# Retiming the attention step schedule: Q projections four slots earlier, with the PV products and the softmax-sum, reciprocal and normalise steps moved later

A Trainium2 kernel in raw Bass, reviewed for correctness before it was run.

## The reference

~~~python
import numpy as np
import jax
import jax.numpy as jnp
def _softmax(x, axis=-1):
    return jax.nn.softmax(x, axis=axis)
def _gelu(x):
    return jax.nn.gelu(x, approximate=True)
def _silu(x):
    return jax.nn.silu(x)
def _sigmoid(x):
    return jax.nn.sigmoid(x)
def _layernorm(x, axis=-1, eps=1e-05):
    m = jnp.mean(x, axis=axis, keepdims=True)
    v = jnp.var(x, axis=axis, keepdims=True)
    return (x - m) / jnp.sqrt(v + eps)
def _scatter_add(tgt, idx, src, axis=0):
    return tgt.at[idx].add(src)
def _segment_sum(src, seg, n):
    return jax.ops.segment_sum(src, seg, n)
kernel_name = 'mk_seq_preln_d1_jaxref_r8_549cf1'
def setup_inputs(seed: int=0):
    np.random.seed(seed)
    _w = jnp.asarray
    def _L0_attn_setup():
        import jax, jax.numpy as jnp
        import numpy as np
        EPS = 1e-05
        HEADS = 16
        DIM_HEAD = 64
        SCALE = DIM_HEAD ** (-0.5)
        def _layernorm(x, g, b):
            mu = jnp.mean(x, axis=-1, keepdims=True)
            var = jnp.var(x, axis=-1, keepdims=True)
            return (x - mu) * jax.lax.rsqrt(var + EPS) * g + b
        key = jax.random.key(seed)
        ks = jax.random.split(key, 4)
        b, n, dim = (2, 256, 128)
        inner = HEADS * DIM_HEAD
        x = jax.random.normal(ks[0], (b, n, dim), dtype=jnp.float32)
        Wq = jax.random.normal(ks[1], (dim, inner), dtype=jnp.float32) * dim ** (-0.5)
        Wkv = jax.random.normal(ks[2], (dim, 2 * DIM_HEAD), dtype=jnp.float32) * dim ** (-0.5)
        Wo = jax.random.normal(ks[3], (inner, dim), dtype=jnp.float32) * inner ** (-0.5)
        return {'x': x, 'ln1_g': jnp.ones((dim,), jnp.float32), 'ln1_b': jnp.zeros((dim,), jnp.float32), 'Wq': Wq, 'Wkv': Wkv, 'Wo': Wo, 'ln2_g': jnp.ones((dim,), jnp.float32), 'ln2_b': jnp.zeros((dim,), jnp.float32)}
    _L0_attn_in = _L0_attn_setup()
    def _L0_ffn_setup():
        import jax, jax.numpy as jnp
        import numpy as np
        H = 128
        F = 512
        E = 8
        TOP_K = 2
        B, S = (1, 256)
        key = jax.random.key(seed)
        k0, k1, k2, k3 = jax.random.split(key, 4)
        hidden_states = jax.random.normal(k0, (B, S, H), dtype=jnp.float32)
        gate_w = jax.random.normal(k1, (E, H), dtype=jnp.float32) * 0.02
        gate_up_w = jax.random.normal(k2, (E, 2 * F, H), dtype=jnp.float32) * 0.02
        down_w = jax.random.normal(k3, (E, H, F), dtype=jnp.float32) * 0.02
        return {'hidden_states': hidden_states, 'gate_w': gate_w, 'gate_up_w': gate_up_w, 'down_w': down_w}
    _L0_ffn_in = _L0_ffn_setup()
    _d = {'L0_attn_x': _L0_attn_in['x'], 'L0_attn_ln1_g': _L0_attn_in['ln1_g'], 'L0_attn_ln1_b': _L0_attn_in['ln1_b'], 'L0_attn_Wq': _L0_attn_in['Wq'], 'L0_attn_Wkv': _L0_attn_in['Wkv'], 'L0_attn_Wo': _L0_attn_in['Wo'], 'L0_attn_ln2_g': _L0_attn_in['ln2_g'], 'L0_attn_ln2_b': _L0_attn_in['ln2_b'], 'L0_ffn_gate_w': _L0_ffn_in['gate_w'], 'L0_ffn_gate_up_w': _L0_ffn_in['gate_up_w'], 'L0_ffn_down_w': _L0_ffn_in['down_w']}
    _x0 = _d['L0_attn_x']
    _d['L0_attn_x'] = jax.random.normal(jax.random.fold_in(jax.random.key(seed), 1), (4, 512, 128), dtype=_x0.dtype)
    del _x0
    return _d
def reference(L0_attn_x, L0_attn_ln1_g, L0_attn_ln1_b, L0_attn_Wq, L0_attn_Wkv, L0_attn_Wo, L0_attn_ln2_g, L0_attn_ln2_b, L0_ffn_gate_w, L0_ffn_gate_up_w, L0_ffn_down_w):
    def _L0_attn_ref(x, ln1_g, ln1_b, Wq, Wkv, Wo, ln2_g, ln2_b):
        import jax, jax.numpy as jnp
        import numpy as np
        EPS = 1e-05
        HEADS = 16
        DIM_HEAD = 64
        SCALE = DIM_HEAD ** (-0.5)
        def _layernorm(x, g, b):
            mu = jnp.mean(x, axis=-1, keepdims=True)
            var = jnp.var(x, axis=-1, keepdims=True)
            return (x - mu) * jax.lax.rsqrt(var + EPS) * g + b
        b, n, dim = x.shape
        xn = _layernorm(x, ln1_g, ln1_b)
        q = xn @ Wq
        kv = xn @ Wkv
        k, v = jnp.split(kv, 2, axis=-1)
        q = q.reshape(b, n, HEADS, DIM_HEAD).transpose(0, 2, 1, 3) * SCALE
        sim = jnp.einsum('bhid,bjd->bhij', q, k)
        attn = jax.nn.softmax(sim.astype(jnp.float32), axis=-1).astype(x.dtype)
        out = jnp.einsum('bhij,bjd->bhid', attn, v)
        out = out.transpose(0, 2, 1, 3).reshape(b, n, HEADS * DIM_HEAD)
        return _layernorm(out @ Wo, ln2_g, ln2_b)
    def _L0_ffn_ref(hidden_states, gate_w, gate_up_w, down_w):
        import jax, jax.numpy as jnp
        import numpy as np
        H = 128
        F = 512
        E = 8
        TOP_K = 2
        B, S = (1, 256)
        b, s, h = hidden_states.shape
        x = hidden_states.reshape(-1, h)
        router_logits = x @ gate_w.T
        probs = jax.nn.softmax(router_logits.astype(jnp.float32), axis=-1)
        topw, sel = jax.lax.top_k(probs, TOP_K)
        topw = topw / jnp.sum(topw, axis=-1, keepdims=True)
        topw = topw.astype(x.dtype)
        combine = jnp.sum(jax.nn.one_hot(sel, E, dtype=x.dtype) * topw[..., None], axis=1)
        gu = jnp.einsum('th,efh->etf', x, gate_up_w)
        gate, up = (gu[..., :F], gu[..., F:])
        hact = up * jax.nn.gelu(gate, approximate=False)
        expert_out = jnp.einsum('etf,ehf->eth', hact, down_w)
        out = jnp.einsum('eth,te->th', expert_out, combine)
        return out.reshape(b, s, h)
    x = L0_attn_x
    x = x + _L0_attn_ref(_layernorm(x, axis=-1), L0_attn_ln1_g, L0_attn_ln1_b, L0_attn_Wq, L0_attn_Wkv, L0_attn_Wo, L0_attn_ln2_g, L0_attn_ln2_b)
    x = x + _L0_ffn_ref(_layernorm(x, axis=-1), L0_ffn_gate_w, L0_ffn_gate_up_w, L0_ffn_down_w)
    return x
_drawn_inputs = setup_inputs
def setup_inputs(seed=0):
    import zlib
    import numpy as np
    out = dict(_drawn_inputs(seed))
    spreads = {'L0_attn_ln1_g': (1.0, 0.2),
     'L0_attn_ln1_b': (0.0, 0.1),
     'L0_attn_ln2_g': (1.0, 0.2),
     'L0_attn_ln2_b': (0.0, 0.1)}
    factors = {'L0_ffn_gate_w': 8.0, 'L0_ffn_gate_up_w': 8.0, 'L0_ffn_down_w': 8.0}
    for name, (base, spread) in spreads.items():
        noise = np.random.default_rng([zlib.crc32(name.encode()), seed]).standard_normal(out[name].shape)
        drawn = base * np.exp(spread * noise) if base else spread * noise
        out[name] = jnp.asarray(drawn.astype(out[name].dtype))
    for name, factor in factors.items():
        out[name] = (out[name] * factor).astype(out[name].dtype)
    return out
~~~

## The kernel before

This version passed the check below.

Parts that the change does not touch are left out, as marked.

~~~python
from contextlib import ExitStack
import concourse.bass as bass
from concourse import mybir
F32 = mybir.dt.float32
F32R = mybir.dt.float32r
U32 = mybir.dt.uint32
ALU = mybir.AluOpType
ACT = mybir.ActivationFunctionType
AX_X = mybir.AxisListType.X
P = 128
HEADS = 16
DH = 64
EPS = 1e-5
UH = 8
UP = UH // 2
JT = 4
TOP_K = 2
Q_SLOTS = 10
SUM_SLOTS = 6
RAW_SLOTS = 5
SPREAD = 32
LOW_ROW = 32
def attention_schedule(units):
    slots, lead = UH * JT, MAX_LEAD
    placed = []
    def place(slot, order, kind, u, a):
        placed.append((slot, order, (kind, u, a)))
    for n, kind in enumerate(IN_STEPS):
        place(FIRST_V_AT if kind in ("V", "VC") else -1000 + n, 4, kind, 0, 0)
        for b in range(1, units // 2):
            place(2 * slots * (b - 1) + IN_AT[n] + (LATER if b == 1 else 0), 4, kind, b, 0)
    for b in range(units // 2 - 1):
        at, lag = (AFTER_AT, 2) if b < units // 2 - 2 else (LATE_AFTER_AT, 0.25)
        for n, kind in enumerate(AFTER_STEPS):
            place(2 * slots * (b + 1) + at[n], 4, kind, b, 0)
        for n in range(TOP_K * JT if b < units // 2 - 2 else EARLY_SENDS):
            place(2 * slots * (b + 1) + at[AFTER_STEPS.index("PLACE")] + lag * n, 4.5, "SEND", b, n)
    for pair in range(units * UP):
        u, p = divmod(pair, UP)
        if pair < 4:
            at = (-30, -11, *FIRST_Q_AT)[pair]
            place(at, 3, "Q", u, p)
            place(at + 1, 3, "QHI", u, p)
            place(-8 if pair == 1 else at + 1, 4, "QLO", u, p)
        else:
            for n, kind in enumerate(("Q", "QHI", "QLO")):
                place(8 * pair - 25, 1.5 + 0.1 * n, kind, u, p)
        for jt in range(JT):
            place(8 * pair + PV_AT[jt], 2, "PV", u, p * JT + jt)
        place(8 * pair + PV_AT[-1] + 1, 1, "RAW", u, p)
    for n in range(units * slots):
        u, a = divmod(n, slots)
        place(n, 0, "EXP", u, a)
        place(n - 15 if n < 12 else (n - 12) // 2 if n < 32 else n - 16 - lead, 1, "MAX", u, a)
    for n, (head, _) in enumerate(shifts(units)):
        place(FIRST_SHIFT_AT[n] if n < 2 else JT * head - lead + 1, 3, "SHIFT", n, 0)
    for u in range(units):
        after = slots * (u + 1)
        if u < units - 1:
            place(after + SUM_AT[0], 2.5, "SUM", u, 0)
            place(after + SUM_AT[1], 2.5, "SUM", u, 1)
            for n, kind in enumerate(RECIP_STEPS):
                place(after + RECIP_AT[n], 5, kind, u, 0)
            for c in range(UP):
                place(after + NORM_AT[c], 1.5, "NORM", u, c)
                place(after + NORM_AT[c] + OUT_LAG, 5, "OUT", u, c)
        else:
            for c, at in enumerate(LAST_SUM_AT):
                place(after + at, 6, "SUM", u, c)
            for n, (kind, a) in enumerate(LAST_STEPS):
                place(after + LAST_SUM_AT[1] + 1, 9 + n, kind, u, a)
    return [step for _, _, step in sorted(placed, key=lambda entry: entry[:2])]
MAX_LEAD = 6
IN_STEPS = ("STAT0", "APPLY0", "XT", "XL", "K", "KL", "V", "VC")
IN_AT = (5, 13, 17, 17, 21, 22, 25, 26)
AFTER_AT = (29, 30, 33, 45, 51, 52, 54, 54, 55, 57, 58, 60, 61, 63, 65, 67, 69, 84, 88, 92, 95)
LATE_AFTER_AT = (29, 30, 33, 40, 45, 47, 48, 48, 49, 50, 52, 53, 54, 54.5, 55, 55, 56, 58, 59, 60, 61)
PV_AT = (7, 7, 11, 11)
NORM_AT = (15, 19, 21, 23)
OUT_LAG = 4
RECIP_STEPS = ("SUMS", "SPREAD", "RECIP", "GATHER")
RECIP_AT = (8, 8, 10, 10)
SUM_AT = (-5, 7)
LAST_SUM_AT = (-5, 4)
LAST_STEPS = (("SUMS", 0), ("SPREAD", 0), ("RECIP", 0), ("GATHER", 0), ("NORM", 0), ("NORM", 1), ("OUT", 0),
              ("NORM", 2), ("OUT", 1), ("NORM", 3), ("OUT", 2), ("OUT", 3))
FIRST_Q_AT = (-3, 3)
FIRST_SHIFT_AT = (-7.5, 2)
FIRST_V_AT = 5
LATER = 8
VECTOR_HEADS = (7,)
WQ_PAIRS = (0, 1, 2, 4, 8)
BUSY = {"start": 20, "K": 8, "MAX": 5, "V": 3, "rows": 1}
def shifts(units):
    return [(0, 2), (2, 2)] + [(head, 4) for head in range(4, units * UH, 4)]
EXPERTS = 8
SLOT = P
ROW = P + 2
NOWHERE = 1 << 20
LIST_TILES = (9, 8)
FIRST_TILES = sum(LIST_TILES)
RAW_TILES = 6
EARLY_ROWS = 2
OPEN = 3
EARLY_SENDS = 0
AFTER_STEPS = ("YT", "YSTAT", "YADD", "XSTAT", "XNORM", "X3T", "LOGIT", "CHOOSE0", "CHOOSE1", "CHOOSE2",
               "CHOOSE3", "CHOOSE4", "CHOOSE5", "CHOOSE6", "CHOOSE7", "RANK", "PLACE", "LIST0", "LIST1", "LIST2", "LIST3")
def kernel_body(nc, x, ln1_g, ln1_b, wq, wkv, wo, ln2_g, ln2_b, gate_wT, gate_upT, downT,
                              eye, head_rows, sum_rows, low_parts, lower, out):
    NB, S, D = x.shape
    T = NB * S
    TPB = S // P
    E = gate_wT.shape[1]
    F = gate_upT.shape[2] // 2
    FC = F // P
    UNITS = NB * HEADS // UH
    PAIRS = HEADS // 2
    SCALE = float(DH) ** -0.5
    assert D == P and S == 4 * P and JT == TPB and UNITS == 2 * NB
    x_t = x.rearrange("b (p t) d -> b p t d", t=TPB)
    out_t = out.rearrange("b (p t) d -> b p t d", t=TPB)
    sorted_rows = nc.dram_tensor("sorted_rows", [(E + 1) * T, ROW], F32).ap()
    parts = nc.dram_tensor("parts", [TOP_K * T, P], F32).ap()
    NT = (TOP_K * T + E * (SLOT - 1)) // SLOT
    REST = NT - FIRST_TILES
    JS = T // SLOT
    for count, batches in ((LIST_TILES[0], NB - 2), (FIRST_TILES, NB - 1)):
        assert count * SLOT < TOP_K * batches * S - E * (SLOT - 1) + SLOT
    LB = NB - 1
    FILLS = (E + 1) * T // S
    steps = attention_schedule(UNITS)
    shift_heads = shifts(UNITS)
    first_heads = [head for head, _ in shift_heads]
    last_unit = UNITS - 1
    with ExitStack() as whole:
        def sb(stack, name, shape, dt=F32):
            return stack.enter_context(nc.sbuf_tensor(name, shape, dt))
        def ps(stack, name, shape):
            return stack.enter_context(nc.psum_tensor(name, shape, F32))
        def sem(name):
            return whole.enter_context(nc.semaphore(name))
        ident = sb(whole, "ident", [P, P])
        minus_half = sb(whole, "minus_half", [P, TPB])
        stats = sb(whole, "stats", [P, TPB, 6])
        moments = sb(whole, "moments", [P, TPB, 2])
        var_eps = sb(whole, "var_eps", [P, TPB])
        rstd = sb(whole, "rstd", [P, TPB])
        neg_mean = sb(whole, "neg_mean", [P, TPB])
        offset = sb(whole, "offset", [P, TPB])
        x1 = sb(whole, "x1", [P, NB * TPB, P])
        yT = sb(whole, "yT", [P, S])
        z = sb(whole, "z", [P, TPB, P])
        x3 = sb(whole, "x3", [P, TPB, P])
        x3T = yT
        xr = sb(whole, "xr", [P, TOP_K, TPB, ROW])
        ids = sb(whole, "ids", [P, NB, TOP_K, TPB], U32)
        before = sb(whole, "before", [P, P])
        ones = sb(whole, "ones", [P, P])
        bases = sb(whole, "bases", [P, E])
        steps_of = sb(whole, "steps_of", [P, E, JS])
        places = sb(whole, "places", [P, REST])
        g2 = sb(whole, "g2", [P, P])
        b2 = sb(whole, "b2", [P, P])
        gw = sb(whole, "gw", [P, E])
        tri = sb(whole, "tri", [P, E, E])
        most = sb(whole, "most", [P, TPB])
        over = sb(whole, "over", [P, TPB])
        pr = sb(whole, "pr", [P, TPB, E])
        cmp = sb(whole, "cmp", [P, TPB, E, E])
        eqs = sb(whole, "eqs", [P, TPB, E, E])
        cnt = sb(whole, "cnt", [P, TPB, E])
        picked = sb(whole, "picked", [P, TPB, E])
        pick = sb(whole, "pick", [P, TOP_K, TPB, E])
        upto = sb(whole, "upto", [P, TPB + 1, E])
        rank = sb(whole, "rank", [P, TPB, E])
        of_pick = sb(whole, "of_pick", [P, TOP_K, TPB, E])
        share = sb(whole, "share", [P, TOP_K, TPB])
        place_f = sb(whole, "place_f", [P, TOP_K, TPB])
        place_i = sb(whole, "place_i", [P, TOP_K, TPB], U32)
        more = sb(whole, "more", [P, E])
        more_upto = sb(whole, "more_upto", [P, E])
        begun = sb(whole, "begun", [P, E + 1])
        turned_from = sb(whole, "turned_from", [P, E])
        taken = sb(whole, "taken", [P, E])
        passed = sb(whole, "passed", [P, REST, E])
        tile_e = sb(whole, "tile_e", [P, REST])
        tile_j = sb(whole, "tile_j", [P, REST])
        tile_at = sb(whole, "tile_at", [P, 2, NT], U32)
        steps_more = sb(whole, "steps_more", [P, E, JS])
        raw_w = sb(whole, "raw_w", [P, E * 2 * F])
        xs_early = sb(whole, "xs_early", [P, EARLY_ROWS, ROW])
        psums = sb(whole, "psums", [P, SUM_SLOTS, S])
        sumsel = sb(whole, "sumsel", [P, 3, 32])
        headsel = sb(whole, "headsel", [P, UP, P], F32R)
        sums = sb(whole, "sums", [P, S])
        spread = sb(whole, "spread", [P, SPREAD])
        rinv = sb(whole, "rinv", [P, SPREAD])
        halves = sb(whole, "halves", [P, 2, SPREAD], F32R)
        rhl = sb(whole, "rhl", [P, S], F32R)
        raw = sb(whole, "raw", [P, RAW_SLOTS, S])
        ao = sb(whole, "ao", [P, 2, S])
        wof = sb(whole, "wof", [P, PAIRS, P])
        q_ps = ps(whole, "q_ps", [P, S])
        pv_ps = ps(whole, "pv_ps", [P, S])
        sum_ps = ps(whole, "sum_ps", [P, S])
        y_ps = ps(whole, "y_ps", [P, S])
        assert (NB - 1) % 2 == 1 and E == EXPERTS and S % SLOT == 0
        half_set = sem("half_set")
        idle_set = sem("idle_set")
        x1_in = [sem(f"x1_in{b}") for b in range(NB)]
        consts_in = sem("consts_in")
        consts2_in = sem("consts2_in")
        ln_stats = sem("ln_stats")
        ln_rstd = sem("ln_rstd")
        dve_own = sem("dve_own")
        pool_own = sem("pool_own")
        y_ready = sem("y_ready")
        xn_ready = sem("xn_ready")
        y_turned = sem("y_turned")
        z_ready = sem("z_ready")
        y_normed = sem("y_normed")
        y_added = sem("y_added")
        x1_offset = sem("x1_offset")
        x3_ready = sem("x3_ready")
        x3_turned = sem("x3_turned")
        x3T_ready = sem("x3T_ready")
        logit_mm = sem("logit_mm")
        logit_less = sem("logit_less")
        prob_exp = sem("prob_exp")
        consts_set = sem("consts_set")
        x3_copied = sem("x3_copied")
        rows_filled = sem("rows_filled")
        picked_ready = sem("picked_ready")
        rank_mm = sem("rank_mm")
        rank_read = sem("rank_read")
        place_ready = sem("place_ready")
        rows_sent = sem("rows_sent")
        tiles_ready = sem("tiles_ready")
        w_in = [sem(f"w_in{e}") for e in range(E)]
        down_mm = sem("down_mm")
        xs_in = [sem(f"xs_in{k}") for k in range(FIRST_TILES)] + [sem(f"xs_pair{n}") for n in range((REST + 1) // 2)]
        def tile_in(k):
            return k if k < FIRST_TILES else FIRST_TILES + (k - FIRST_TILES) // 2
        def tiles_with(k):
            return sum(tile_in(n) == tile_in(k) for n in range(NT))
        count = {"dve": 0, "pool": 0, "ln": 0, "ln_pool": 0, "ln_dve": 0}
        def link(dve, ins):
            ins.then_inc(dve_own, 1)
            count["dve"] += 1
            dve.wait_ge(dve_own, count["dve"])
        def link_pool(pool, ins):
            ins.then_inc(pool_own, 1)
            count["pool"] += 1
            pool.wait_ge(pool_own, count["pool"])
        norm_of = {"STAT0": xn_ready, "YSTAT": y_normed, "XSTAT": x3_ready}
        applied = [(norm_of[kind], b + 2 if kind == "STAT0" else b + 1) for kind, b, _ in
                   [*steps, *((kind, LB, 0) for kind in AFTER_STEPS)] if kind in norm_of]
        def ln_moments(dve, tile):
            if count["ln_dve"]:
                dve.wait_ge(ln_rstd, count["ln_dve"])
            count["ln_dve"] += 1
            for t in range(TPB):
                last = nc.vector.bn_stats(stats[:, t, :], tile[:, t, :])
            link(dve, last)
            for t in range(TPB):
                last = nc.vector.bn_aggr(moments[:, t, :], stats[:, t, :])
            last.then_inc(ln_stats, 1)
        def ln_rsqrt(pool, twice=False):
            scale, add = (1.0 + EPS, EPS * EPS) if twice else (1.0, EPS)
            count["ln_pool"] += 1
            pool.wait_ge(ln_stats, count["ln_pool"])
            if count["ln_pool"] >= 2:
                pool.wait_ge(*applied[count["ln_pool"] - 2])
            nc.gpsimd.tensor_scalar(neg_mean[:, :], moments[:, :, 0], -1.0, 1.0, ALU.mult, ALU.mult)
            link_pool(pool, nc.gpsimd.tensor_scalar(var_eps[:, :], moments[:, :, 1], scale, add, ALU.mult, ALU.add))
            link_pool(pool, nc.gpsimd.tensor_tensor(rstd[:, :], var_eps[:, :], minus_half[:, :], ALU.pow))
            nc.gpsimd.tensor_tensor(offset[:, :], neg_mean[:, :], rstd[:, :], ALU.mult).then_inc(ln_rstd, 1)
        def ln_apply(act, dst, src, tiles=range(TPB)):
            count["ln"] += 1
            act.wait_ge(ln_rstd, count["ln"])
            for t in tiles:
                last = nc.scalar.activation(dst[:, t, :], src[:, t, :], ACT.Identity, bias=offset[:, t:t + 1],
                                            scale=rstd[:, t:t + 1])
# ... lines 284 to 653 left out
        with ExitStack() as att:
# ... lines 655 to 938 left out
            def _(pe):
# ... lines 940 to 955 left out
                for kind, u, a in steps:
# ... lines 957 to 1021 left out
                    if kind == "PV":
                        pair, jt = divmod(a, JT)
                        k = u * UP + pair
                        pe.wait_ge(exp_done, k * 2 * JT + JT + jt + 1)
                        if a == 0:
# ... lines 1027 to 1043 left out
        with ExitStack() as moe:
            GU, DN = 2 * F, FC * P
# ... lines 1046 to 1048 left out
            EOW = 16
# ... lines 1050 to 1076 left out
            BETWEEN = {"YT": 3, "YSTAT": 3, "YADD": 4, "XSTAT": 4, "XNORM": 5, "X3T": 6, "LOGIT": 6, "CHOOSE0": 6, "CHOOSE1": 7,
# ... lines 1078 to 1080 left out
            SEND_AT = 9
            ROW_SENDS = range(SEND_AT, SEND_AT + TOP_K * TPB * 2 // 3 + 1)
            assert SEND_AT >= BETWEEN["PLACE"] and EOW >= TOP_K * TPB + 4
            BEHIND = ("LOGIT",)
# ... lines 1085 to 1096 left out
            VECTOR_LOW = 3
# ... lines 1098 to 1380 left out
def kernel(**inputs):
# ... lines 1382 to 1398 left out
    for name, a in data.items():
        arrays[f"in_{name}"] = a
        args.append(nc.dram_tensor(f"in_{name}", a.shape, _mybir.dt.from_np(a.dtype), kind="ExternalInput").ap())
    out = nc.dram_tensor("out_0", data["x"].shape, F32, kind="ExternalOutput").ap()
# ... lines 1403 to 1406 left out
~~~

## The change

The change regroups the attention pipeline so that the four PV steps of a head pair run back to back at slot `8 * pair + 11`, after all eight exponentials of the pair have been scheduled. The second row-sum step, the reciprocal chain and the normalise steps move later to follow. The Q projections of pairs 4 and above move four slots earlier, which gives the split into high and low parts more time before the MAX products read them. Buffer sizes and arithmetic stay as they were.

~~~diff
--- before.py
+++ after.py
@@ -43,9 +43,9 @@
             place(at + 1, 3, "QHI", u, p)
             place(-8 if pair == 1 else at + 1, 4, "QLO", u, p)
         else:
             for n, kind in enumerate(("Q", "QHI", "QLO")):
-                place(8 * pair - 25, 1.5 + 0.1 * n, kind, u, p)
+                place(8 * pair - 29, 1.5 + 0.1 * n, kind, u, p)
         for jt in range(JT):
             place(8 * pair + PV_AT[jt], 2, "PV", u, p * JT + jt)
         place(8 * pair + PV_AT[-1] + 1, 1, "RAW", u, p)
     for n in range(units * slots):
@@ -74,14 +74,14 @@
 IN_STEPS = ("STAT0", "APPLY0", "XT", "XL", "K", "KL", "V", "VC")
 IN_AT = (5, 13, 17, 17, 21, 22, 25, 26)
 AFTER_AT = (29, 30, 33, 45, 51, 52, 54, 54, 55, 57, 58, 60, 61, 63, 65, 67, 69, 84, 88, 92, 95)
 LATE_AFTER_AT = (29, 30, 33, 40, 45, 47, 48, 48, 49, 50, 52, 53, 54, 54.5, 55, 55, 56, 58, 59, 60, 61)
-PV_AT = (7, 7, 11, 11)
-NORM_AT = (15, 19, 21, 23)
+PV_AT = (11, 11, 11, 11)
+NORM_AT = (19, 20, 22, 24)
 OUT_LAG = 4
 RECIP_STEPS = ("SUMS", "SPREAD", "RECIP", "GATHER")
-RECIP_AT = (8, 8, 10, 10)
-SUM_AT = (-5, 7)
+RECIP_AT = (12, 12, 14, 14)
+SUM_AT = (-5, 11)
 LAST_SUM_AT = (-5, 4)
 LAST_STEPS = (("SUMS", 0), ("SPREAD", 0), ("RECIP", 0), ("GATHER", 0), ("NORM", 0), ("NORM", 1), ("OUT", 0),
               ("NORM", 2), ("OUT", 1), ("NORM", 3), ("OUT", 2), ("OUT", 3))
 FIRST_Q_AT = (-3, 3)
~~~

## The check

The check is the build for the chip, then a run in the instruction-level simulator with its race detector on. The run must end, and the outputs must be finite and agree with the reference within bounds. The ways it can end:

A. it passes
B. a data race: two accesses to the same memory (SBUF, PSUM or DRAM) that nothing orders, a PSUM bank conflict among them
C. a semaphore race: a wait that different increments can meet, or an increment or clear that is not ordered with a wait and can change what the wait sees
D. deadlock or hang: instructions wait on each other for ever, whether the build finds the cycle, the simulator stops, or the run times out
E. NaN or inf turns up in an output or on the way
F. wrong values: finite, but they differ from the reference by more than the check allows
G. a read of memory that was never written or still holds another tile's data, or an access out of bounds
H. the build refuses the kernel: no space, an operand or instruction that the hardware rules do not allow, or a check of the builder such as low-precision accumulation
I. the chip stops the program with an error

## The review, before the run

Only the order of `steps` changes. Each engine walks that list, so the risks are a wait that now precedes its own producer in a stream, and a buffer whose reuse relied on the old order. Many waits are in parts not shown, so some conclusions rest on the indexing style that is visible.

**Q order at the start (least trusted).** Pairs 0 to 3 take fixed slots `(-30, -11, *FIRST_Q_AT)`, with `FIRST_Q_AT = (-3, 3)`.
- Pair 3 therefore has Q at (3, 3), QHI at (4, 3) and QLO at (4, 4).
- Pair 4 uses `8 * pair - 29`, which is slot 3. Its Q, QHI and QLO land at (3, 1.5), (3, 1.6) and (3, 1.7).
- The sort key is `entry[:2]`, so all three steps of pair 4 now come before pair 3's Q. Before the change pair 4 sat at slot 7 and pairs ran strictly in index order.

There is one `q_ps` of `[P, S]`, which is a whole PSUM bank. Q of pair 4 must wait for earlier contents to be split out.

The visible PV wait counts by pair index: `k = u * UP + pair` and `pe.wait_ge(exp_done, k * 2 * JT + JT + jt + 1)`. If Q does likewise, TensorE at Q(4) waits for four completed splits. Only three can exist, because Q(3) stands behind Q(4) in the same stream. TensorE then stops for good, and ACT and VectorE stop behind it.

If only the bank wait followed issue order, QHI(4) would still wait for five Q products while Q(3) waits for pair 4's split. That is also a cycle. If Q(4) were not held at all, a count of four splits could be met without pair 3. MAX of pair 3 at slot 6 could then read an unready slot, which is a race. Only counters kept wholly in issue order survive.

**Q slots later on.** Q of pair k is at 8k-29. Even if ten slots mean five pairs, EXP of pair k-5 ends at 8k-33. That is safe by TensorE order. MAX starts at 8k-22, after Q.

**xT, K and V.** Batch b's first Q is at 64(b-1)+35. For b = 1, XT and XL are at 25 and VC at 34, so the inputs are earlier. The last PV of batch b-2 is at 64(b-1)+3, before V at 25. Safe, given the double buffering the old order already required.

**PV and the exponent tiles.** PV(k) follows EXP 8k+11 in TensorE's stream. With B score banks and N exponent tiles, reaching it needs N + B >= 12. The old split at 7 and 11 needed about 10. N is not shown, so this is a second, smaller deadlock risk.

**pv_ps and raw.** RAW stays at 8k+12, between PV(k) at 8k+11 and PV(k+1) at 8k+19. With five raw slots, RAW(k+5) for c = 0 is at unit-relative 20, and NORM(0) is at 19. It fits by one slot.

**ao, two slots.** OUT falls at 23, 24, 26 and 28. NORM(2) at 22 now precedes OUT(0) at 23 on the shared slot, and NORM(3) at (24, 1.5) precedes OUT(1) at (24, 5). The old schedule already had NORM(3) before OUT(1) at slot 23. If the multiply waits on VectorE, TensorE still reaches OUT(0). MAX at 23 needs at most the MAX at 22, which VectorE handles before NORM(2). No cycle found.

**Sums and reciprocal.** SUM(1) at 11 precedes SUMS at 12, GATHER at 14 and NORM at 19. The next SUM(0) is at 27. A six-slot psums ring may stall but shows no cycle.

**y_ps.** OUT(3) at 28 precedes YT at 29. Safe.

**Shapes, dtypes and numerics.** Unchanged.

Chances: A 18%, B 7%, C 2%, D 65%, E 1%, F 3%, G 1%, H 3%, I 0%.

Forecast: D

## The result

The version deadlocked.

~~~text
DeadlockException: Deadlock detected!
simulate(): machine quiescent with 41 timeline(s) still parked — deadlock:
  core 0 I-1010: parked on SemWait { wait: SyncWait { sync_type: semaphore, id: 188, ant_name: Some("q_hi"), wait_mode: sem_ge_imm, wait_value: Some(9), wait_reg: None }, receive_overhead_ns: 7 }
  core 0 I-1012: parked on DeviceAcquire { device: Engine { engine: DVE, component: WAIT_STAGE }, role: OTHER, parts: DeviceParts { mask: 65535, mode: 0 } }
  core 0 I-1014: parked on DeviceAcquire { device: Engine { engine: DVE, component: WAIT_STAGE }, role: OTHER, parts: DeviceParts { mask: 65535, mode: 0 } }
  core 0 I-1016: parked on DeviceAcquire { device: Engine { engine: DVE, component: WAIT_STAGE }, role: OTHER, parts: DeviceParts { mask: 65535, mode: 0 } }
  core 0 I-1018: parked on DeviceAcquire { device: Engine { engine: DVE, component: WAIT_STAGE }, role: OTHER, parts: DeviceParts { mask: 65535, mode: 0 } }
  core 0 I-1020: parked on DeviceAcquire { device: Engine { engine: DVE, component: WAIT_STAGE }, role: OTHER, parts: DeviceParts { mask: 65535, mode: 0 } }
  core 0 I-1022: parked on DeviceAcquire { device: Engine { engine: DVE, component: WAIT_STAGE }, role: OTHER, parts: DeviceParts { mask: 65535, mode: 0 } }
  core 0 I-1024: parked on DeviceAcquire { device: Engine { engine: DVE, component: WAIT_STAGE }, role: OTHER, parts: DeviceParts { mask: 65535, mode: 0 } }
  core 0 I-1026: parked on DeviceAcquire { device: Engine { engine: DVE, component: WAIT_STAGE }, role: OTHER, parts: DeviceParts { mask: 65535, mode: 0 } }
  core 0 I-1034: parked on DeviceAcquire { device: Engine { engine: DVE, component: ISSUE_QUEUE }, role: OTHER, parts: DeviceParts { mask: 65535, mode: 0 } }
  core 0 I-2244: parked on SemWait { wait: SyncWait { sync_type: semaphore, id: 187, ant_name: Some("q_mm"), wait_mode: sem_ge_imm, wait_value: Some(5), wait_reg: None }, receive_overhead_ns: 8 }
  core 0 I-2245: parked on DeviceAcquire { device: Engine { engine: Activation, component: WAIT_STAGE }, role: OTHER, parts: DeviceParts { mask: 65535, mode: 0 } }
  core 0 I-2247: parked on DeviceAcquire { device: Engine { engine: Activation, component: WAIT_STAGE }, role: OTHER, parts: DeviceParts { mask: 65535, mode: 0 } }
  core 0 I-2249: parked on DeviceAcquire { device: Engine { engine: Activation, component: WAIT_STAGE }, role: OTHER, parts: DeviceParts { mask: 65535, mode: 0 } }
  core 0 I-2250: parked on DeviceAcquire { device: Engine { engine: Activation, component: WAIT_STAGE }, role: OTHER, 
~~~

## The repair

A later version passed the same check. Against the failing version:

~~~diff
--- before.py
+++ after.py
@@ -31,20 +31,20 @@
             place(2 * slots * (b - 1) + IN_AT[n] + (LATER if b == 1 else 0), 4, kind, b, 0)
     for b in range(units // 2 - 1):
         at, lag = (AFTER_AT, 2) if b < units // 2 - 2 else (LATE_AFTER_AT, 0.25)
         for n, kind in enumerate(AFTER_STEPS):
             place(2 * slots * (b + 1) + at[n], 4, kind, b, 0)
         for n in range(TOP_K * JT if b < units // 2 - 2 else EARLY_SENDS):
             place(2 * slots * (b + 1) + at[AFTER_STEPS.index("PLACE")] + lag * n, 4.5, "SEND", b, n)
     for pair in range(units * UP):
         u, p = divmod(pair, UP)
-        if pair < 4:
-            at = (-30, -11, *FIRST_Q_AT)[pair]
+        if pair < 5:
+            at = (-30, -11, *FIRST_Q_AT, 7)[pair]
             place(at, 3, "Q", u, p)
             place(at + 1, 3, "QHI", u, p)
             place(-8 if pair == 1 else at + 1, 4, "QLO", u, p)
         else:
             for n, kind in enumerate(("Q", "QHI", "QLO")):
                 place(8 * pair - 29, 1.5 + 0.1 * n, kind, u, p)
         for jt in range(JT):
             place(8 * pair + PV_AT[jt], 2, "PV", u, p * JT + jt)
         place(8 * pair + PV_AT[-1] + 1, 1, "RAW", u, p)
~~~

## Why

**Fault.** The change replaces `place(8 * pair - 25, 1.5 + 0.1 * n, kind, u, p)` with `place(8 * pair - 29, ...)` for pairs 4 and up. Pairs 0 to 3 keep fixed places from `(-30, -11, *FIRST_Q_AT)`, with `FIRST_Q_AT = (-3, 3)`.

The schedule is sorted by `entry[:2]`, which is (slot, order). Around the seam between the two rules the places are:

| step | pair 3 | pair 4 before | pair 4 after |
|---|---|---|---|
| Q | (3, 3) | (7, 1.5) | (3, 1.5) |
| QHI | (4, 3) | (7, 1.6) | (3, 1.6) |
| QLO | (4, 4) | (7, 1.7) | (3, 1.7) |

All three steps of pair 4 now come before any step of pair 3. Pair 5 is at slot 11, behind both.

**How the message follows.** The Q, QHI and QLO code is left out, so the engine of each step is inferred from the parks.
- ScalarE: QHI of pair 4 stands ahead of QHI of pair 3. I-2244 waits for `q_mm` to reach 5. That fits "product of pair 4 done" counted by pair index, 4 + 1, with one increment per Q.
- VectorE: QLO of pair 4 stands ahead of QLO of pair 3. I-1010 waits for `q_hi` to reach 9. That fits two increments per pair and the first one of pair 4, 2 * 4 + 1.
- TensorE: Q of pair 4 stands ahead of Q of pair 3.

The fifth increment of `q_mm` must come from Q of pair 3, the fifth Q in TensorE's order. There is one bank, `q_ps = ps(whole, "q_ps", [P, S])`, with S = 512 fp32 columns. If pair 4's Q was issued, that Q has to wait until pair 4's product has been split, while pair 4's QHI is waiting for that Q; if it was not, the Q of pair 3 stands behind it in TensorE's stream. `q_hi` therefore also stays below 9. ScalarE and VectorE take instructions in order, so the later ones queue at `WAIT_STAGE` and `ISSUE_QUEUE`.

The list of parks is cut off before any TensorE entry. TensorE may already be stuck at Q of pair 4, wanting a fourth split when three pairs have been split. It may instead have issued that Q and be stuck at Q of pair 3. Both leave `q_mm` below 5, and the evidence does not choose between them.

**Repair.** Two lines do the work: `if pair < 5:` and `at = (-30, -11, *FIRST_Q_AT, 7)[pair]`. Pair 4 moves to Q (7, 3), QHI (8, 3) and QLO (8, 4). That is after pair 3 at slots 3 and 4, and before pair 5 at 8 * 5 - 29 = 11. Issue order and pair index agree again, and the waits need no change. The first MAX of pair 4 is n = 32, at 32 - 16 - 6 = 10, so its Q is still early enough. This cures the cycle rather than silencing the check.

The repair leaves `8 * pair - 29` for pairs 5 and up, and also `PV_AT`, `NORM_AT`, `RECIP_AT` and `SUM_AT` as the change set them. Since that version passed, those lines did not cause the deadlock.

## On a chip

A chip would very likely hang too, ending in an execution timeout. The Trainium skill, "TensorE: Matmul & The Clock Gate", says ScalarE and VectorE queues are strict FIFO, and "Debugging Trainium Hangs" names unsatisfiable semaphore waits as a cause of hangs; no chip run is shown.

## The review in hindsight

The forecast was right, and so was the cause. The deciding step was to compute both placement rules at the seam, 8 * 4 - 29 = 3 against `FIRST_Q_AT`'s 3, and then to apply the sort key, where 1.5 comes before 3. The review then tied this to waits counted by pair index and to the single `q_ps` bank. Its sentence "QHI(4) would still wait for five Q products" is the parked `q_mm` value of 5.

It led with TensorE stopping at Q of pair 4 and gave the wait for five products as the fallback. The cut-off message does not say where TensorE stopped, and both branches end in the same deadlock.

The second deadlock risk it listed, PV(k) behind EXP 8k+11 against too few score banks and exponent tiles, did not materialise. The repair keeps `PV_AT = (11, 11, 11, 11)` and passes. The tile count N is in lines left out, and the review said so.

## What to carry to other kernels

When a schedule is built from a hand-placed start and a formula for the rest, a shift of the formula must be checked at the seam: compute the last special entry and the first regular one, with their tie-break keys. If waits are counted by an item's index, check that every engine whose increments are counted issues the items in index order; one swapped pair around a single shared buffer can be enough to deadlock. Where each item adds one, a wait value of index + 1 in a deadlock message can name the waiting item; check whether that item came too early.
